# A change to a kernel

A Trainium2 kernel in raw Bass. Each change is traced through the code before it is run; then its result is given, and at the end why.

## The inputs

From the reference program:

~~~python
kernel_name = 'mk_perceiver_d1_seqx_r2_05b1f0'
~~~

The reference program's inputs, by name, type and shape:

~~~text
x: float32 [32, 32, 512]
ctx_1024: float32 [32, 257, 512]
mask_1x1xSxS2_ik0: int32 [1, 1, 32, 257]
L0_xattn_W_q: float32 [512, 512]
L0_xattn_b_q: float32 [512]
L0_xattn_W_k: float32 [512, 512]
L0_xattn_b_k: float32 [512]
L0_xattn_W_v: float32 [512, 512]
L0_xattn_b_v: float32 [512]
L0_xattn_W_o: float32 [512, 512]
L0_xattn_b_o: float32 [512]
L0_attn_Wq: float32 [512, 512]
L0_attn_Wk: float32 [512, 512]
L0_attn_Wv: float32 [512, 512]
L0_attn_Wg: float32 [512, 512]
L0_attn_bg: float32 [512]
L0_attn_Wo: float32 [512, 512]
L0_attn_bo: float32 [512]
L0_attn_ln_gamma: float32 [512]
L0_attn_ln_beta: float32 [512]
L0_ffn_W1: float32 [2048, 512]
L0_ffn_b1: float32 [2048]
L0_ffn_W2: float32 [512, 2048]
L0_ffn_b2: float32 [512]
~~~

## The kernel

This version passes the check below. Parts that the changes do not touch are left out, as marked.

~~~python
from contextlib import ExitStack
import numpy as np
import concourse.bass as bass
from concourse import mybir
ALU = mybir.AluOpType
ACT = mybir.ActivationFunctionType
AX_X = mybir.AxisListType.X
F32 = mybir.dt.float32
F32R = mybir.dt.float32r
BF16 = mybir.dt.bfloat16
I32 = mybir.dt.int32
RADD = bass.bass_isa.ReduceOp.add
P = 128
# ... lines 14 to 19 left out
T = B * S // P
SPT = P // S
FF = 2048
FC = FF // P
# ... lines 24 to 30 left out
def build_block(nc, x, ctx_t, last_t, mask, ident, decay,
                w_xq, w_xk, w_xv, w_xo, w_q, w_k, w_v, w_g, w_o, w_1, w_2,
                b_xq, b_xk, b_xv, b_xo, b_g, b_o, gamma, beta, b_1, b_2, last_values, out):
    with ExitStack() as stack:
# ... lines 35 to 39 left out
        def sem(name):
            return stack.enter_context(nc.semaphore(name))
        K = 1024
        X = sb("X", [T, D], F32, 0)
        w1q = sb("w1q", [C, FF], BF16, 16 * K)
        w2q = sb("w2q", [FC, D], BF16, 32 * K)
# ... lines 46 to 71 left out
        R = U + 80 * K
        END = 229344 - BASE
        wk, wv = pair("wk", [C, D], U), pair("wv", [C, D], U + 16 * K)
        qT = [sb(f"qT{half}", [C, 512], F32, U + (32 + 16 * half) * K) for half in range(2)]
        OT = sb("OT", [C, B * S], F32, U + 64 * K)
        row_xo = sb("row_xo", [D], F32, U + 64 * K)
        xT = [pair(f"xT{half}", [C, 512], R + 16 * K * half) for half in range(2)]
# ... lines 79 to 105 left out
        row_b1 = sb("row_b1", [FF], F32, U)
# ... lines 107 to 116 left out
        h_sb, hq = sb("h_sb", [FF], F32, R + 48 * K), sb("hq", [FF], BF16, R + 56 * K)
        hqT = sb("hqT", [FC, P], BF16, R + 60 * K)
        yq, yqT = sb("yq", [D], BF16, R + 74 * K), sb("yqT", [C, P], BF16, R + 75 * K)
        assert R + 76 * K <= END
        bank = [stack.enter_context(nc.psum_tensor(f"bank{i}", [P, 512], F32)) for i in range(8)]
        bank_b = {i: bank[i][:, :].bitcast(BF16) for i in (0, 5, 6)}
        x_landed, ident_landed, small_landed = (
            [sem(f"x{k}_landed") for k in range(T // 2)], sem("ident_landed"), sem("small_landed"))
        stage_landed = [sem("stage0_landed"), sem("stage1_landed")]
        weights_high, weights_low = sem("weights_high"), sem("weights_low")
        placed_landed = {"v": sem("v_landed"), "g": sem("g_landed")}
        placed_high, placed_low, b1_landed = sem("placed_high"), sem("placed_low"), sem("b1_landed")
        inputs_set, exponents_set, residual_biased = sem("inputs_set"), sem("exponents_set"), sem("residual_biased")
        x_stats, x_moments, x_veps, x_rstd = sem("x_stats"), sem("x_moments"), sem("x_veps"), sem("x_rstd")
        x_scaled, x_turned, xT_high, xT_low = sem("x_scaled"), sem("x_turned"), sem("xT_high"), sem("xT_low")
        last_projected, last_kept, last_stored = sem("last_projected"), sem("last_kept"), sem("last_stored")
        q_projected, q_kept = sem("q_projected"), sem("q_kept")
        context_landed, context_high, context_split = sem("context_landed"), sem("context_high"), sem("context_split")
        last_landed, queries_picked = [sem("last0_landed"), sem("last1_landed")], sem("queries_picked")
        keys_projected, keys_kept = sem("keys_projected"), sem("keys_kept")
        values_projected, values_kept = sem("values_projected"), sem("values_kept")
        scores_ready, scores_masked, exps_ready = sem("scores_ready"), sem("scores_masked"), sem("exps_ready")
        sums_inverted, mixed_summed = sem("sums_inverted"), sem("mixed_summed")
        probs_turned, probs_kept = sem("probs_turned"), sem("probs_kept")
        last_weighed, mixed, mixed_kept = sem("last_weighed"), sem("mixed"), sem("mixed_kept")
        mixed_turned, OT_kept = sem("mixed_turned"), sem("OT_kept")
        ffn_landed = [sem("ffn0_landed"), sem("ffn1_landed")]
        ffn_summed, ffn_step, ffn_scaled = sem("ffn_summed"), sem("ffn_step"), sem("ffn_scaled")
        o_high, o_low, o_projected, o_added = sem("o_high"), sem("o_low"), sem("o_projected"), sem("o_added")
        rows_landed = sem("rows_landed")
        t_stats, t_moments, t_veps, t_rstd = sem("t_stats"), sem("t_moments"), sem("t_veps"), sem("t_rstd")
        t_scaled, t_turned, tT_high, tT_low = sem("t_scaled"), sem("t_turned"), sem("tT_high"), sem("tT_low")
        t_projected, qkv_kept = sem("t_projected"), sem("qkv_kept")
        gates_biased, tanh_ready, gates_ready = sem("gates_biased"), sem("tanh_ready"), sem("gates_ready")
        qk_turned, tqT_kept, tkT_kept = sem("qk_turned"), sem("tqT_kept"), sem("tkT_kept")
        s_ready, s_decayed, retained = sem("s_ready"), sem("s_decayed"), sem("retained")
        rT_kept, r_turned = sem("rT_kept"), sem("r_turned")
        r_stats, r_moments, r_veps, r_rstd = sem("r_stats"), sem("r_moments"), sem("r_veps"), sem("r_rstd")
        r_scaled, r_shifted, r_gated = sem("r_scaled"), sem("r_shifted"), sem("r_gated")
        g_turned, gT_high, gT_low = sem("g_turned"), sem("gT_high"), sem("gT_low")
        r_projected, r_added, t_rebiased = sem("r_projected"), sem("r_added"), sem("t_rebiased")
        y_stats, y_moments, y_veps, y_rstd = sem("y_stats"), sem("y_moments"), sem("y_veps"), sem("y_rstd")
        y_scaled, y_step, y_rounded, y_ready = sem("y_scaled"), sem("y_step"), sem("y_rounded"), sem("y_ready")
        y_turned, yT_kept = sem("y_turned"), sem("yT_kept")
# ... lines 161 to 167 stand in the diff
        def later(n):
            return not isinstance(n, int) or n >= 1
        def hold(dve, place, signal, value):
            dve.wait_ge(signal, value)
            dve.memset(carrier[:, place:place + 1], 0.0)
        def chunked(w):
            return w.rearrange("(c p) n -> p c n", p=P)
        def product(pe, to, left, right):
            for c in range(C):
                for i, j in ((0, 0), (0, 1), (1, 0)):
                    last = pe.matmul(to, left(i, c), right(j, c), start=(c == 0 and i + j == 0),
                                     stop=(c == C - 1 and i == 1))
            return last
        staged_weights = [(w_xq, wxq), (w_xk, wk), (w_xv, wv), (w_xo, wxo)] + [
            (w, wt[n]) for w, n in ((w_q, "q"), (w_k, "k"), (w_o, "o"))]
        small = [(bxq[:, :], b_xq), (bxk[:, :], b_xk), (bxv[:, :], b_xv),
                 (lastT[:, :, :], last_t.rearrange("c p b -> p c b")),
                 (row_xo[:, :], b_xo.unsqueeze(0).broadcast_to([P, D]))]
        small += [(mask_i[S * j:S * (j + 1), :], mask) for j in range(HG)]
        tail_rows = [(dec[:, :, :, :], decay)]
        tail_rows += [(r[:, :], v.unsqueeze(0).broadcast_to([P, D])) for r, v in (
            (row_gamma, gamma), (row_beta, beta), (row_bg, b_g), (row_bo, b_o), (row_b2, b_2))]
        def staged_ready(eng, n):
            eng.wait_ge(stage_landed[n % 2], 16 * (n // 2 + 1))
        O_BANK = (0, 1, 7)
# ... lines 193 to 198 stand in the diff
                if n >= 2:
                    sp.wait_ge(weights_low, n - 1)
                    if n == 4:
                        sp.wait_ge(last_projected, 1)
                sp.dma_start(stage[n % 2][:, :, :], chunked(staged_weights[n][0])).then_inc(stage_landed[n % 2], 16)
            def load_tokens(k):
                part = slice(2 * k, 2 * k + 2)
                sp.dma_start(X[:, part, :], x.rearrange("(t p) d -> p t d", p=P)[:, part, :]).then_inc(x_landed[k], 16)
            load_tokens(0)
            load_tokens(1)
            load_weight(0)
            load_tokens(2)
            load_tokens(3)
            load_weight(1)
            load_weight(2)
            sp.wait_ge(inputs_set, 2)
            sp.dma_start(raw[:, :, 0:KEYS], ctx_t[:, :, 0, :].rearrange("c p k -> p c k")).then_inc(context_landed, 16)
            sp.wait_ge(last_kept, 2 * C - 1)
            sp.dma_start(last_values, vlast[0:B, :].rearrange("b (j w) -> b j w", j=HG)).then_inc(last_stored, 16)
            sp.wait_ge(last_stored, 16)
            def load_last(b, par):
                sp.dma_start(v_last[par][:, :, :],
                             last_values[bass.ds(b, 1), :, :].rearrange("b j w -> (b j) w").unsqueeze(1).broadcast_to(
                                 [HG, S, C * DH])).then_inc(last_landed[par], 16)
            load_last(0, 0)
            def load(b, par):
                sp.wait_ge(context_split, b)
                sp.dma_start(raw[:, :, 0:KEYS],
                             ctx_t[:, :, bass.ds(b, 1), :].rearrange("c p b k -> p c (b k)")).then_inc(context_landed, 16)
                if later(b - 1):
                    sp.wait_ge(last_weighed, b - 1)
                load_last(b, par)
            load(1, 1)
            with sp.Fori(1, B // 2) as i:
                load(2 * i, 0)
                load(2 * i + 1, 1)
            sp.wait_ge(ffn_step, 24)
            load_weight(3)
            load_weight(4)
            sp.wait_ge(queries_picked, B)
            for w, n in ((w_v, "v"), (w_g, "g")):
                sp.dma_start(placed[n][:, :, :], chunked(w)).then_inc(placed_landed[n], 16)
            load_weight(5)
            load_weight(6)
            sp.wait_ge(OT_kept, B)
            for dst, src in tail_rows:
# ... lines 245 to 253 stand in the diff
            def turn_x(t):
                pe.wait_ge(x_scaled, t + 1)
                if t >= 2:
                    pe.wait_ge(xT_low, t - 1)
                for c in range(C):
                    last = pe.transpose(bank[t % 2][:, c * P:(c + 1) * P], xn[:, t % 2, c * P:(c + 1) * P], idf[:, :])
                last.then_inc(x_turned, 1)
            def project_queries(n):
                half, g = n // C, n % C
                if g == 0:
                    pe.wait_ge(xT_low, (half + 1) * C)
                if n >= C:
                    pe.wait_ge(q_kept, n - C + 1)
                product(pe, bank[4 + n % 4][:, :], lambda i, c: wxq[i][:, c, g * P:(g + 1) * P],
                        lambda j, c: xT[half][j][:, c, :]).then_inc(q_projected, 1)
            pe.wait_ge(ident_landed, 16)
            for t in range(C):
                turn_x(t)
            pe.wait_ge(weights_low, 1)
            for k in range(2):
                project_queries(k)
                turn_x(4 + 2 * k)
                turn_x(5 + 2 * k)
            project_queries(2)
            project_queries(3)
            pe.wait_ge(small_landed, 16 * len(small))
            project_queries(4)
            project_queries(5)
            staged_ready(pe, 2)
            for c in range(C):
                last = pe.matmul(bank[3][0:B, :], lastT[:, c, :], stage[0][:, c, :], start=(c == 0), stop=(c == C - 1))
            last.then_inc(last_projected, 1)
            project_queries(6)
            project_queries(7)
            pe.wait_ge(weights_low, 3)
            def project_keys(b, par):
                pe.wait_ge(context_split, b + 1)
                for m in range(C):
                    if m == 0 and later(b):
                        pe.wait_ge(keys_kept, 4 * b)
                    if m in (1, 2) and later(b):
                        pe.wait_ge(values_kept, 2 * b - 2 + m)
                    if m == 3:
# ... lines 297 to 299 left out
            def project_values(b, par, half):
                pe.wait_ge(keys_kept, 4 * b + 2 + half)
                product(pe, bank[1 + half][:, :], lambda i, c: ctxs[par][i][:, c, half * P:(half + 1) * P],
# ... lines 303 to 313 left out
            def turn(b):
                pe.wait_ge(exps_ready, 4 * b + 4)
                for half in range(2):
                    for g in range(C):
                        last = pe.transpose(bank[4 + half][:, g * P:(g + 1) * P],
                                            probs[:, g, half * P:(half + 1) * P], idf[:, :])
                    last.then_inc(probs_turned, 1)
            def mix(b, par):
                pe.wait_ge(probs_kept, 2 * b + 2)
                pe.wait_ge(values_kept, 2 * b + 2)
                if later(b):
                    pe.wait_ge(OT_kept, b)
                for g in range(C):
                    for half in range(2):
                        for j in range(HG):
                            h = HG * g + (j - g) % HG
                            last = pe.matmul(bank[3][DH * j:DH * (j + 1), g * DH:(g + 1) * DH],
                                             pT[:, half, g, j * S:(j + 1) * S], vals[:, par, half, h * DH:(h + 1) * DH],
                                             start=(half == 0), stop=(half == 1))
# ... lines 333 to 336 left out
            def sequence(b, par):
                project_keys(b, par)
                if later(b - 1):
                    turn_mixed(b - 2)
                project_values(b, par, 0)
                if later(b):
# ... lines 343 to 345 left out
                if later(b):
# ... lines 347 to 350 left out
            with pe.Fori(1, B // 2) as i:
# ... lines 352 to 358 left out
                        lambda j, c: wxo[j][:, c, :]).then_inc(o_projected, 1)
            turn_mixed(B - 2)
            pe.wait_ge(weights_low, 4)
            pe.wait_ge(values_kept, 2 * B)
            project_output(0)
            project_output(1)
            turn(B - 1)
            project_output(2)
            mix(B - 1, 1)
            project_output(3)
            turn_mixed(B - 1)
            project_output(4)
            project_output(5)
            def turn_tokens(t):
                pe.wait_ge(t_scaled, t + 1)
                if later(t):
                    pe.wait_ge(gates_biased, t)
                for c in range(C):
                    last = pe.transpose(bank[2][:, c * P:(c + 1) * P], tn[:, c * P:(c + 1) * P], idf[:, :])
                last.then_inc(t_turned, 1)
            def project_tokens(t, n, ffn=True):
                if isinstance(t, int) and t == 0:
                    pe.wait_ge(*((weights_low, 5), (weights_low, 6), (placed_low, 1), (placed_low, 2))[n])
                    if n < 2:
                        pe.wait_ge(o_added, T - 1 + n)
                if n == 0:
                    pe.wait_ge(tT_low, t + 1)
                    if ffn:
                        pe.wait_ge(yT_kept, t - 1)
                if n == 1 and later(t):
                    pe.wait_ge(s_decayed, 4 * t)
                if n == 2 and ffn:
                    pe.wait_ge(h_biased, 4 * (t - 2) + 3)
                if n == 3 and later(t):
                    pe.wait_ge(gT_low, t)
                product(pe, bank[QKVG_BANK[n]][:, :], lambda i, c: tT[i][:, c, :],
                        lambda j, c: wt["qkvg"[n]][j][:, c, :]).then_inc(t_projected, 1)
            def turn_queries_keys(t):
                for n, source in enumerate((q_sb, k_sb)):
                    pe.wait_ge(qkv_kept, 3 * t + 1 + n)
                    for c in range(C):
                        last = pe.transpose(bank[n][:, c * P:(c + 1) * P], source[:, c * P:(c + 1) * P], idf[:, :])
                    last.then_inc(qk_turned, 1)
            def retention_scores(t, down, more):
# ... lines 403 to 410 stand in the diff
                        last = pe.matmul(bank[S_BANK[j]][:, g * P:(g + 1) * P], tkT[rows, g, :], tqT[rows, g, :],
                                         start=True, stop=True)
                        if g == C - 1:
                            last.then_inc(s_ready, 1)
            def retain(t):
                if later(t):
                    pe.wait_ge(r_added, t)
                pe.wait_ge(s_decayed, 4 * t + 4)
                for g in range(C):
                    for j in range(HG):
                        h = HG * g + j
                        last = pe.matmul(bank[4][DH * j:DH * (j + 1), g * P:(g + 1) * P],
                                         v_sb[:, h * DH:(h + 1) * DH], s_sb[:, j, g, :], start=True, stop=True)
                last.then_inc(retained, 1)
            def turn_retained(t, fed):
                if later(fed):
                    pe.wait_ge(ffn_biased, fed)
                pe.wait_ge(rT_kept, t + 1)
                for c in range(C):
                    last = pe.transpose(bank[7][:, c * P:(c + 1) * P], rT_sb[:, c, :], idf[:, :])
                last.then_inc(r_turned, 1)
            def turn_gated(t):
                pe.wait_ge(r_gated, t + 1)
                for c in range(C):
                    last = pe.transpose(bank[2][:, c * P:(c + 1) * P], r_sb[:, c * P:(c + 1) * P], idf[:, :])
                last.then_inc(g_turned, 1)
            def project_gated(t, to, ffn=True):
                pe.wait_ge(gT_low, t + 1)
                if isinstance(t, int) and t == 0:
                    pe.wait_ge(weights_low, 7)
                if ffn:
                    pe.wait_ge(h_biased, 4 * t)
                product(pe, bank[to][:, :], lambda i, c: gT[i][:, c, :],
                        lambda j, c: wt["o"][j][:, c, :]).then_inc(r_projected, 1)
            def turn_quantised(t):
                pe.wait_ge(y_ready, t + 1)
                for c in range(C):
                    last = pe.transpose(bank_b[0][:, c * P:(c + 1) * P], yq[:, c * P:(c + 1) * P], idb[:, :])
                last.then_inc(y_turned, 1)
            def feed_up(t, quarters):
                pe.wait_ge(yT_kept, t + 1)
                for n in quarters:
                    for c in range(C):
                        last = pe.matmul(bank[UP_BANK[n]][:, :], yqT[:, c, :], w1q[:, c, n * 512:(n + 1) * 512],
                                         start=(c == 0), stop=(c == C - 1))
                    last.then_inc(hidden, 1)
            def turn_hidden(t):
                for half in range(2):
                    pe.wait_ge(h_ready, 2 * t + 1 + half)
                    for c in range(FC // 2):
                        f = half * FC // 2 + c
                        last = pe.transpose(bank_b[5 + half][:, c * P:(c + 1) * P], hq[:, f * P:(f + 1) * P], idb[:, :])
                    last.then_inc(h_turned, 1)
# ... lines 464 to 470 stand in the diff
            def tail(t, back=True, down=True, more=True):
                project_tokens(t, 0, down)
                project_tokens(t, 1, down)
                if back:
                    turn_gated(t - 1)
                project_tokens(t, 2, down)
# ... lines 477 to 484 stand in the diff
                    feed_down(t - 2)
                if more:
                    turn_tokens(t + 1)
                if back:
                    turn_quantised(t - 1)
                retain(t)
                if back:
                    feed_up(t - 1, (0, 1))
                turn_retained(t, 0 if not down else t - 1 if more else t - 2)
                if back:
                    feed_up(t - 1, (2, 3))
            turn_tokens(0)
            project_output(T - 2)
            pe.wait_ge(OT_kept, B)
            project_output(T - 1)
            tail(0, back=False, down=False)
            tail(1, down=False)
            with pe.Fori(2, T - 1) as t:
                tail(t)
            tail(T - 1, more=False)
            pe.wait_ge(h_biased, 4 * (T - 2) + 2)
            turn_hidden(T - 3)
            pe.wait_ge(r_scaled, T)
            feed_down(T - 3, range(FC // 2))
            turn_gated(T - 1)
            feed_down(T - 3, range(FC // 2, FC))
            project_gated(T - 1, 1, False)
            turn_hidden(T - 2)
            feed_down(T - 2, range(FC // 2), 2)
            turn_quantised(T - 1)
            feed_down(T - 2, range(FC // 2, 3 * FC // 4), 2)
            pe.wait_ge(h_biased, 4 * (T - 1))
            feed_up(T - 1, range(4))
            feed_down(T - 2, range(3 * FC // 4, FC), 2)
            turn_hidden(T - 1)
            pe.wait_ge(ffn_biased, T - 2)
            feed_down(T - 1)
        @block.scalar
        def _(act):
            act.dma_start(idf[:, :], ident).then_inc(ident_landed, 16)
            for dst, src in small:
                act.dma_start(dst, src).then_inc(small_landed, 16)
            def split_weight(n):
# ... lines 528 to 533 left out
            def keep_queries(n):
                half, g = n // C, n % C
                act.wait_ge(q_projected, n + 1)
                act.activation(qT[half][:, g, :], bank[4 + n % 4][:, :], ACT.Identity,
# ... lines 538 to 570 left out
            def keep_values(b, par, half):
                act.wait_ge(values_projected, 2 * b + half + 1)
                act.activation(vals[:, par, half, :], bank[1 + half][:, :], ACT.Copy).then_inc(values_kept, 1)
            def keep_turned(b):
                for half in range(2):
                    act.wait_ge(probs_turned, 2 * b + half + 1)
                    act.activation(pT[:, half, :, :], bank[4 + half][:, :].rearrange("p (g n) -> p g n", g=C), ACT.Copy).then_inc(probs_kept, 1)
            def sequence(b, par):
                if later(b):
# ... lines 580 to 582 left out
                if later(b):
# ... lines 584 to 588 left out
                if later(b):
# ... lines 590 to 598 left out
            with act.Fori(1, C + 1) as i:
# ... lines 600 to 603 left out
            with act.Fori(C + 1, B // 2 - 1) as i:
# ... lines 605 to 607 left out
            act.wait_ge(queries_picked, B)
            split_weight(3)
            sequence(B - 1, 1)
            def tokens_high(t):
                act.wait_ge(t_turned, t + 1)
                act.activation(tT[0][:, :, :], bank[2][:, :].rearrange("p (c n) -> p c n", c=C), ACT.Copy).then_inc(tT_high, 1)
            def output_high(k):
                part = slice(256 * k, 256 * k + 256)
                if k == T // 2 - 1:
                    act.wait_ge(OT_kept, B)
                act.activation(oT[0][:, :, part], OT[:, :, part], ACT.Copy).then_inc(o_high, 1)
            def split_placed(n):
                act.wait_ge(placed_landed[n], 16)
                act.activation(wt[n][0][:, :, :], placed[n][:, :, :], ACT.Copy).then_inc(placed_high, 1)
            act.wait_ge(keys_projected, C * B)
            act.wait_ge(OT_kept, B - 4)
            output_high(0)
            for g in range(C):
                exponentiate(B - 1, g)
            output_high(1)
            output_high(2)
            keep_turned(B - 1)
            act.wait_ge(values_projected, 2 * B)
            split_weight(4)
            output_high(3)
            split_placed("v")
            tokens_high(0)
            act.wait_ge(o_low, T // 2)
            split_weight(5)
            act.wait_ge(mixed, B)
            split_placed("g")
            def keep_projected(t, n):
                act.wait_ge(t_projected, 4 * t + n + 1)
                act.activation((q_sb, k_sb, v_sb)[n][:, :], bank[QKVG_BANK[n]][:, :], ACT.Copy).then_inc(qkv_kept, 1)
            def keep_queries_keys(t):
                for n, (to, kept) in enumerate(((tqT, tqT_kept), (tkT, tkT_kept))):
                    act.wait_ge(qk_turned, 2 * t + n + 1)
                    act.activation(to[:, :, :], bank[n][:, :].rearrange("p (c n) -> p c n", c=C), ACT.Copy).then_inc(kept, 1)
            def activate_hidden(t, n):
                act.wait_ge(h_biased, 4 * t + n + 1)
                part = h_sb[:, n * 512:(n + 1) * 512]
                act.activation(part, part, ACT.Gelu).then_inc(h_active, 1)
            def gated_high(t):
                act.wait_ge(g_turned, t + 1)
# ... lines 652 to 658 stand in the diff
                act.wait_ge(y_turned, t + 1)
                act.activation(yqT[:, :, :], bank_b[0][:, 0:D].rearrange("p (c n) -> p c n", c=C), ACT.Copy).then_inc(yT_kept, 1)
            def tail(t, back=True, down=True, more=True):
                if down:
                    for n in range(4):
                        activate_hidden(t - 2, n)
                keep_projected(t, 0)
                keep_projected(t, 1)
                if back:
# ... lines 668 to 676 stand in the diff
                    tokens_high(t + 1)
                if back:
                    keep_quantised(t - 1)
                act.wait_ge(retained, t + 1)
                act.activation(rT_sb[:, :, :], bank[4][:, :].rearrange("p (g n) -> p g n", g=C), ACT.Copy).then_inc(rT_kept, 1)
            act.wait_ge(o_projected, T)
            split_weight(6)
            tail(0, back=False, down=False)
            tail(1, down=False)
            with act.Fori(2, T - 1) as t:
                tail(t)
            tail(T - 1, more=False)
            activate_hidden(T - 2, 0)
            activate_hidden(T - 2, 1)
            keep_hidden(T - 3, 0)
            keep_hidden(T - 3, 1)
            activate_hidden(T - 2, 2)
            activate_hidden(T - 2, 3)
            gated_high(T - 1)
            keep_hidden(T - 2, 0)
            keep_hidden(T - 2, 1)
            keep_quantised(T - 1)
            for n in range(4):
                activate_hidden(T - 1, n)
            keep_hidden(T - 1, 0)
            keep_hidden(T - 1, 1)
        @block.gpsimd
        def _(pool):
            pool.memset(minus_half[:, :], -0.5).then_inc(exponents_set, 1)
            pool.memset(minus_one[:, :], -1.0).then_inc(exponents_set, 1)
            pool.memset(eps_ln[:, :], ATT_EPS).then_inc(exponents_set, 1)
            pool.memset(eps_retention[:, :], RET_EPS).then_inc(exponents_set, 1)
            pool.wait_ge(exponents_set, 4)
            def invert_deviation(norm, eps, n, n_moments, moments, veps, rstd, t):
                _, mom, ve, rs = norm
                pool.wait_ge(moments, n_moments)
                pool.tensor_tensor(ve[:, 0:n], mom[:, 0:n, 1], eps[:, 0:n], ALU.add).then_inc(veps, 1)
                pool.wait_ge(veps, t + 1)
                pool.tensor_tensor(rs[:, 0:n], ve[:, 0:n], minus_half[:, 0:n], ALU.pow).then_inc(rstd, 1)
            for k in range(T // 2):
                part = [v[:, 2 * k:2 * k + 2] for v in x_norm]
                invert_deviation(part, eps_ln, 2, 2 * k + 2, x_moments, x_veps, x_rstd, k)
            pool.wait_ge(small_landed, 16 * len(small))
# ... lines 720 to 723 left out
            def pick_queries(b, par, half):
                if later(b - 1):
                    pool.wait_ge(scores_ready, 4 * (b - 1))
                pool.tensor_copy(qs[par][:, :, :],
                                 qT[half][:, :, bass.ds(b * S - 512 * half, S)]).then_inc(queries_picked, 1)
# ... lines 729 to 740 left out
            def scale_weights():
                steps = (
# ... lines 743 to 745 left out
                    lambda: pool.tensor_scalar(w_scale[:, :], w_total[:, :], 1.0 / (FF * D), QUANT_EPS, ALU.mult, ALU.max),
# ... lines 747 to 774 left out
            for n in range(8, 16):
                half = (2 * n - 6) // 16
                pick_queries(2 * n - 6, 0, half)
                quantise_chunk(n, lambda: pick_queries(2 * n - 5, 1, half))
            with pool.Fori(13, B // 2) as i:
# ... lines 780 to 796 left out
            with pool.Fori(1, T - 1) as t:
# ... lines 798 to 802 left out
        def _(dve):
# ... lines 804 to 827 left out
            def split_context(b, par):
                dve.wait_ge(context_landed, 16 * b + 16)
                if later(b - 1):
# ... lines 831 to 870 left out
            def mask_scores(b, g):
                if g == 0 and later(b):
# ... lines 873 to 880 left out
            def weigh_last(b, par, nth):
                dve.wait_ge(last_landed[par], 16 * nth + 16)
                if later(b):
# ... lines 884 to 900 left out
            def sequence(b, par, nth, more=True):
                if later(b):
                    for g in range(C):
                        mask_scores(b - 1, g)
                if later(b):
                    invert_sums(b - 1)
                if later(b - 1):
                    keep_output(b - 2)
                if more:
# ... lines 910 to 912 left out
                if later(b):
# ... lines 914 to 917 left out
            with dve.Fori(1, B // 2 - 1) as i:
# ... lines 919 to 921 left out
            sequence(B - 1, 1, B // 2 - 1, more=False)
# ... lines 923 to 983 left out
                dve.tensor_scalar(scales[:, 1:2], scales[:, 0:1], QUANT_EPS, 1.0 / QB, ALU.max, ALU.mult).then_inc(step, 1)
                dve.wait_ge(step, 4 * n + 2)
                dve.reciprocal(scales[:, 2:3], scales[:, 1:2]).then_inc(step, 1)
                dve.tensor_scalar(scales[:, 3:4], scales[:, 1:2], w_scale[:, weight:weight + 1], None, ALU.mult).then_inc(step, 1)
                dve.wait_ge(step, 4 * n + 4)
            def measure_normed(t):
                moments_of(tile(t), y_norm, y_stats, y_moments, t + 1, 5)
            def quantise_tokens(t):
                dve.wait_ge(y_rstd, t + 1)
                dve.tensor_scalar(y_sb[:, :], tile(t), y_norm[1][:, 0, 0:1], y_norm[3][:, 0:1],
                                  ALU.subtract, ALU.mult).then_inc(y_scaled, 1)
                dve.wait_ge(y_scaled, t + 1)
                dve.tensor_reduce(y_quant[:, 0:1], y_sb[:, :], AX_X, ALU.max, apply_absolute_value=True).then_inc(y_step, 1)
                quantiser(y_quant, y_step, t, 0)
                dve.tensor_scalar(y_sb[:, :], y_sb[:, :], y_quant[:, 2:3], ROUND, ALU.mult, ALU.add).then_inc(y_rounded, 1)
                dve.wait_ge(y_rounded, t + 1)
                dve.tensor_scalar(yq[:, :], y_sb[:, :], ROUND, QB, ALU.subtract, ALU.min).then_inc(y_ready, 1)
            def bias_hidden(t, n):
                part = slice(n * 512, (n + 1) * 512)
                dve.wait_ge(hidden, 4 * t + n + 1)
                dve.scalar_tensor_tensor(out=h_sb[:, part], in0=bank[UP_BANK[n]][:, :], scalar=y_quant[:, 3:4],
                                         in1=row_b1[:, part], op0=ALU.mult, op1=ALU.add).then_inc(h_biased, 1)
            def gate(t):
                dve.wait_ge(t_projected, 4 * t + 4)
                dve.tensor_tensor(z_sb[:, :], bank[QKVG_BANK[3]][:, :], row_bg[:, :], ALU.add).then_inc(gates_biased, 1)
            def finish_gate(t):
                dve.wait_ge(tanh_ready, t + 1)
                dve.scalar_tensor_tensor(out=z_sb[:, :], in0=th_sb[:, :], scalar=1.0, in1=z_sb[:, :],
                                         op0=ALU.add, op1=ALU.mult).then_inc(gates_ready, 1)
            def decay_scores(t):
                for j in range(HG):
                    dve.wait_ge(s_ready, 4 * t + j + 1)
                    dve.tensor_tensor(s_sb[:, j, :, :], bank[S_BANK[j]][:, :].rearrange("p (c n) -> p c n", c=C),
                                      dec[:, j, :, :], ALU.mult).then_inc(s_decayed, 1)
            def measure_part(t, n, parts):
                size = FF // parts
                dve.wait_ge(h_active, 4 * t + (n + 1) * 4 // parts)
                dve.tensor_reduce(h_max[:, n:n + 1], h_sb[:, n * size:(n + 1) * size], AX_X, ALU.max,
                                  apply_absolute_value=True).then_inc(h_measured, 1)
            def scale_hidden(t, parts, measured, scales):
                dve.wait_ge(h_measured, measured)
                dve.tensor_reduce(scales[:, 0:1], h_max[:, 0:parts], AX_X, ALU.max).then_inc(h_step, 1)
                quantiser(scales, h_step, t, 1)
            def quantise_hidden(t, half, scales=h_quant):
# ... lines 1028 to 1033 stand in the diff
                moments_of(bank[7][:, :], r_norm, r_stats, r_moments, t + 1, 6)
                dve.wait_ge(r_moments, t + 1)
                dve.scalar_tensor_tensor(out=r_sb[:, :], in0=bank[7][:, :], scalar=r_norm[1][:, 0, 0:1],
                                         in1=row_gamma[:, :], op0=ALU.subtract, op1=ALU.mult).then_inc(r_scaled, 1)
            def gate_retained(t):
                dve.wait_ge(r_rstd, t + 1)
                dve.wait_ge(r_scaled, t + 1)
                dve.scalar_tensor_tensor(out=r_sb[:, :], in0=r_sb[:, :], scalar=r_norm[3][:, 0:1],
                                         in1=row_beta[:, :], op0=ALU.mult, op1=ALU.add).then_inc(r_shifted, 1)
                dve.wait_ge(r_shifted, t + 1)
                dve.wait_ge(gates_ready, t + 1)
                dve.tensor_tensor(r_sb[:, :], r_sb[:, :], z_sb[:, :], ALU.mult).then_inc(r_gated, 1)
            def add_forward(t, part=h_sb[:, 0:D], scales=h_quant, place=7):
                dve.wait_ge(ffn_projected, t + 1)
                dve.scalar_tensor_tensor(out=part, in0=bank[place][:, :], scalar=scales[:, 3:4],
                                         in1=row_b2[:, :], op0=ALU.mult, op1=ALU.add).then_inc(ffn_biased, 1)
                dve.wait_ge(ffn_biased, t + 1)
                dve.tensor_tensor(tile(t), tile(t), part, ALU.add).then_inc(out_ready, 1)
                dve.wait_ge(out_ready, t + 1)
            def gated_low(t):
                dve.wait_ge(gT_high, t + 1)
                dve.scalar_tensor_tensor(out=gT[1][:, :, :], in0=bank[2][:, :].rearrange("p (c n) -> p c n", c=C),
                                         scalar=0.5, in1=gT[0][:, :, :].bitcast(F32), op0=ALU.mult,
                                         op1=ALU.subtract).then_inc(gT_low, 1)
            def add_retained(t, place):
                dve.wait_ge(r_projected, t + 1)
                dve.wait_ge(t_rebiased, t + 1)
                dve.tensor_tensor(tile(t), tile(t), bank[place][:, :], ALU.add).then_inc(r_added, 1)
                hold(dve, 7, r_added, t + 1)
            def tail(t, back=True, down=True, more=True):
                if back:
                    scale_retained(t - 1)
                if down:
                    bias_hidden(t - 2, 0)
                if back:
                    gate_retained(t - 1)
                if down:
                    for n in range(1, 4):
                        bias_hidden(t - 2, n)
                if down:
                    measure_part(t - 2, 0, 2)
                    measure_part(t - 2, 1, 2)
                    scale_hidden(t - 2, 2, 2 * (t - 2) + 2, h_quant)
                if back:
                    gated_low(t - 1)
                if down:
                    quantise_hidden(t - 2, 0)
                    quantise_hidden(t - 2, 1)
                if more:
                    measure_tokens(t + 1)
                if back:
                    add_retained(t - 1, 4)
                    measure_normed(t - 1)
                if more:
                    scale_tokens(t + 1)
                if back:
                    quantise_tokens(t - 1)
                gate(t)
                decay_scores(t)
                if down and more:
                    add_forward(t - 2)
                finish_gate(t)
                if more:
                    tokens_low(t + 1)
            dve.wait_ge(o_added, T)
            dve.wait_ge(rows_landed, 16 * len(tail_rows))
            tail(0, back=False, down=False)
            dve.wait_ge(b1_landed, 16)
            tail(1, down=False)
            with dve.Fori(2, T - 1) as t:
                tail(t)
            tail(T - 1, more=False)
            dve.wait_ge(h_ready, 2 * (T - 2))
            bias_hidden(T - 2, 0)
            bias_hidden(T - 2, 1)
            scale_retained(T - 1)
            gate_retained(T - 1)
            bias_hidden(T - 2, 2)
            bias_hidden(T - 2, 3)
            measure_part(T - 2, 0, 4)
            measure_part(T - 2, 1, 4)
            gated_low(T - 1)
# ... lines 1116 to 1122 stand in the diff
            quantise_hidden(T - 2, 1, last_quant)
            quantise_tokens(T - 1)
            add_forward(T - 3, part=r_sb[:, :])
            dve.wait_ge(h_ready, 2 * (T - 1))
            for n in range(4):
                bias_hidden(T - 1, n)
            for n in range(4):
                measure_part(T - 1, n, 4)
            scale_hidden(T - 1, 4, 2 * (T - 2) + 8, h_quant)
            quantise_hidden(T - 1, 0)
            quantise_hidden(T - 1, 1)
            add_forward(T - 2, part=r_sb[:, :], scales=last_quant, place=2)
            add_forward(T - 1, part=r_sb[:, :])
def shape_constants():
    ident = np.eye(P, dtype=np.float32)
    gammas = 1.0 - 2.0 ** (-5.0 - np.arange(H, dtype=np.float64))
    s, t = np.meshgrid(np.arange(P), np.arange(P), indexing="ij")
    seen = (s // S == t // S) & (t >= s)
    decay = np.where(seen[None], gammas[:, None, None] ** np.maximum(t - s, 0)[None], 0.0) / np.sqrt(float(DH))
    decay = decay.reshape(C, HG, P, P).transpose(2, 1, 0, 3)
    return ident, np.ascontiguousarray(decay.astype(np.float32))
def layout(inputs):
    f = {n: np.asarray(a) for n, a in inputs.items()}
    ident, decay = shape_constants()
    ctx = f["ctx_1024"]
    def by_place(a):
        heads = a.reshape(C, HG, DH, -1)
        return np.stack([np.stack([heads[g, (p - g) % HG] for g in range(C)]) for p in range(HG)]).reshape(D, -1)
    turned = ctx.transpose(2, 0, 1).reshape(C, P, B, KEYS)
    arrays = {
        "x": f["x"].reshape(B * S, D), "ctx_t": turned, "last_t": turned[:, :, :, KEYS - 1],
        "mask": f["mask_1x1xSxS2_ik0"].reshape(S, KEYS), "ident": ident, "decay": decay,
        "w_xq": f["L0_xattn_W_q"], "w_xk": f["L0_xattn_W_k"], "w_xv": f["L0_xattn_W_v"], "w_xo": by_place(f["L0_xattn_W_o"]),
        "w_q": f["L0_attn_Wq"], "w_k": f["L0_attn_Wk"], "w_v": f["L0_attn_Wv"], "w_g": f["L0_attn_Wg"],
        "w_o": f["L0_attn_Wo"], "w_1": f["L0_ffn_W1"].T, "w_2": f["L0_ffn_W2"].T,
        "b_xq": f["L0_xattn_b_q"].reshape(C, P).T, "b_xk": f["L0_xattn_b_k"].reshape(C, P).T,
        "b_xv": by_place(f["L0_xattn_b_v"]).reshape(C, P).T, "b_xo": f["L0_xattn_b_o"], "b_g": f["L0_attn_bg"],
        "b_o": f["L0_attn_bo"], "gamma": f["L0_attn_ln_gamma"], "beta": f["L0_attn_ln_beta"],
        "b_1": f["L0_ffn_b1"], "b_2": f["L0_ffn_b2"],
    }
    return {n: np.ascontiguousarray(a) for n, a in arrays.items()}
def kernel(**inputs):
    import concourse.bacc as bacc
    from concourse.bass_utils import run_bass_kernel_spmd
# ... lines 1167 to 1175 left out
~~~

## The check

Each version is built for the chip and then run in the instruction-level simulator with its race detector on. The run must end, and the outputs must be finite and agree with the reference within bounds. A version can fail by a data race, a semaphore race, a deadlock, NaN or inf, wrong values, a read of memory that it has not written, or a refusal by the build. The simulator fills memory that was never written with NaN and refuses most reads of bytes that still belong to an earlier tile. The race detector takes semaphore waits and drains, with what follows from them, as order. Queue order serves between TensorE's matmuls and transposes, except in the row-tile case below; on another engine it does not order a compute instruction's write after an earlier compute instruction's read, whatever the distance. It also counts as data races, when nothing orders them, two engines on one PSUM bank and 32-partition quadrant, reads included; two matmuls from different row tiles of one tiling mode into one bank and quadrant; and two Pool instructions in which different Q7 cores both read or both write the same 16 partitions, the cores being counted from each operand's start partition. A wait on an engine's compute instruction covers its earlier compute instructions. Most reads of SBUF or PSUM bytes last written under another tensor's name are refused, padding included.

## Change 1, to the kernel above

~~~diff
--- before.py
+++ after.py
@@ -161,7 +161,7 @@
         hidden, h_biased, h_active = sem("hidden"), sem("h_biased"), sem("h_active")
         h_step, h_rounded, h_ready = sem("h_step"), sem("h_rounded"), sem("h_ready")
         h_measured = sem("h_measured")
-        h_turned, hT_kept = sem("h_turned"), sem("hT_kept")
+        h_turned, hT_kept, hT_landed = sem("h_turned"), sem("hT_kept"), sem("hT_landed")
         ffn_projected, ffn_biased, out_ready, stored = (
             sem("ffn_projected"), sem("ffn_biased"), sem("out_ready"), sem("stored"))
         block = stack.enter_context(nc.Block())
@@ -193,6 +193,7 @@
         QKVG_BANK = (0, 1, 3, 2)
         S_BANK = (5, 6, 3, 1)
         UP_BANK = (5, 6, 3, 4)
+        TURNED = T - 3
         @block.sync
         def _(sp):
             def load_weight(n):
@@ -245,9 +246,22 @@
                 sp.dma_start(dst, src).then_inc(rows_landed, 16)
             sp.wait_ge(o_projected, T)
             sp.dma_start(row_b1[:, :], b_1.unsqueeze(0).broadcast_to([P, FF])).then_inc(b1_landed, 16)
-            with sp.Fori(0, T) as t:
+            def turn_hidden(t):
+                if later(t):
+                    sp.wait_ge(ffn_projected, t)
+                for half in range(2):
+                    sp.wait_ge(h_ready, 2 * t + 1 + half)
+                    sp.dma_start_transpose(hqT[:, half * FC // 2:(half + 1) * FC // 2, :],
+                                           hq[:, half * FF // 2:(half + 1) * FF // 2]).then_inc(hT_landed, 16)
+            def store(t):
                 sp.wait_ge(out_ready, t + 1)
                 sp.dma_start(out[bass.ds(t * P, P), :], X[:, bass.ds(t, 1), :].rearrange("p t d -> p (t d)")).then_inc(stored, 16)
+            turn_hidden(0)
+            with sp.Fori(1, TURNED) as t:
+                turn_hidden(t)
+                store(t - 1)
+            with sp.Fori(TURNED - 1, T) as t:
+                store(t)
             sp.wait_ge(stored, 16 * T)
         @block.tensor
         def _(pe):
@@ -403,8 +417,6 @@
                 pe.wait_ge(tqT_kept, t + 1)
                 pe.wait_ge(tkT_kept, t + 1)
                 pe.wait_ge(qkv_kept, 3 * t + 3)
-                if down and more:
-                    pe.wait_ge(hT_kept, 2 * (t - 2) + 2)
                 for g in range(C):
                     for j in range(HG):
                         rows = slice(DH * j, DH * (j + 1))
@@ -464,7 +476,10 @@
             def feed_down(t, chunks=range(FC), to=7):
                 for f in chunks:
                     if f % (FC // 2) == 0:
-                        pe.wait_ge(hT_kept, 2 * t + 1 + f // (FC // 2))
+                        if isinstance(t, int) and t >= TURNED:
+                            pe.wait_ge(hT_kept, 2 * (t - TURNED) + 1 + f // (FC // 2))
+                        else:
+                            pe.wait_ge(hT_landed, 32 * t + 16 + 16 * (f // (FC // 2)))
                     last = pe.matmul(bank[to][:, :], hqT[:, f, :], w2q[:, f, :], start=(f == 0), stop=(f == FC - 1))
                 if chunks[-1] == FC - 1:
                     last.then_inc(ffn_projected, 1)
@@ -477,8 +492,6 @@
                 if back:
                     project_gated(t - 1, 4, down)
                 turn_queries_keys(t)
-                if down and more:
-                    turn_hidden(t - 2)
                 project_tokens(t, 3, down)
                 retention_scores(t, down, more)
                 if down and more:
@@ -652,7 +665,7 @@
                 act.activation(gT[0][:, :, :], bank[2][:, :].rearrange("p (c n) -> p c n", c=C), ACT.Copy,
                                scale=0.5).then_inc(gT_high, 1)
             def keep_hidden(t, half):
-                act.wait_ge(h_turned, 2 * t + half + 1)
+                act.wait_ge(h_turned, 2 * (t - TURNED) + half + 1)
                 act.activation(hqT[:, half * FC // 2:(half + 1) * FC // 2, :],
                                bank_b[5 + half][:, :].rearrange("p (c n) -> p c n", n=P), ACT.Copy).then_inc(hT_kept, 1)
             def keep_quantised(t):
@@ -668,9 +681,6 @@
                     gated_high(t - 1)
                 keep_projected(t, 2)
                 keep_queries_keys(t)
-                if down and more:
-                    keep_hidden(t - 2, 0)
-                    keep_hidden(t - 2, 1)
                 act.wait_ge(gates_biased, t + 1)
                 act.activation(th_sb[:, :], z_sb[:, :], ACT.Tanh, scale=0.5).then_inc(tanh_ready, 1)
                 if more:
@@ -1028,6 +1038,8 @@
                 part = slice(half * FF // 2, (half + 1) * FF // 2)
                 dve.tensor_scalar(h_sb[:, part], h_sb[:, part], scales[:, 2:3], ROUND, ALU.mult, ALU.add).then_inc(h_rounded, 1)
                 dve.wait_ge(h_rounded, 2 * t + half + 1)
+                if half == 0 and later(t) and not (isinstance(t, int) and t > TURNED):
+                    dve.wait_ge(hT_landed, 32 * t)
                 dve.tensor_scalar(hq[:, part], h_sb[:, part], ROUND, QB, ALU.subtract, ALU.min).then_inc(h_ready, 1)
             def scale_retained(t):
                 dve.wait_ge(r_turned, t + 1)
@@ -1116,7 +1128,7 @@
             measure_part(T - 2, 2, 4)
             measure_part(T - 2, 3, 4)
             scale_hidden(T - 2, 4, 2 * (T - 2) + 4, last_quant)
-            dve.wait_ge(h_turned, 2 * (T - 2))
+            dve.wait_ge(h_turned, 2)
             quantise_hidden(T - 2, 0, last_quant)
             add_retained(T - 1, 1)
             measure_normed(T - 1)
~~~

### Trace

1. The diff, hunk by hunk.
- Semaphores: `hT_landed` is added.
- Constants: `TURNED = T - 3`.
- Sync queue: `turn_hidden` issues two `dma_start_transpose` per tile from `hq` into `hqT`, each adding 16 to `hT_landed`. The store loop is split in two.
- `retention_scores`: the wait on `hT_kept` goes.
- `feed_down`: waits on `hT_landed` for early tiles, and on a rebased `hT_kept` for late ones.
- TensorE `tail`: `turn_hidden(t - 2)` goes (banks 5 and 6).
- ScalarE: `keep_hidden` has a rebased `h_turned` count, and its two calls in `tail` go.
- VectorE: `quantise_hidden` gains `wait_ge(hT_landed, 32 * t)` before half 0. The late `h_turned` wait becomes 2.

2. Sizes. `OT` has B*S columns, and `qT` has two halves of 512, so B*S = 1024, T = 8 and TURNED = 5. `hq` is bf16 [128, 2048]; `hqT` is bf16 [128, 16, 128]. One transpose moves [128, 1024] to [128, 8, 128].

3. Which tiles go where? TensorE used to turn tiles 0 to 4 in tails 2 to 6, and tiles 5, 6, 7 after the loop. Sync now does `turn_hidden(0)`, then t = 1..4 with `store(0..3)`, then stores 4..7. That gives tiles 0 to 4 by DMA and eight stores, matching `stored` at 16*T. Nothing is missed.

4. Rebased counts. For tile 5 TensorE raises `h_turned` to 1, 2, and `keep_hidden(5, half)` waits 1, 2. Tile 6 waits 3, 4 and tile 7 waits 5, 6. `feed_down(5)` waits `hT_kept` 1 and 2, and `feed_down(7)` waits 5 and 6. The late VectorE wait `h_turned >= 2` means tile 5 has been turned before tile 6 overwrites `hq`. These counts agree.

5. Is `hq` overwritten under a DMA? `quantise_hidden(t, 0)` waits `hT_landed >= 32 * t`, the full total of tiles 0..t-1. For t = 0 in the register loop it waits for 0. For t = 5, in `tail(T - 1)`, it waits 160 = 32*5. Half 1 follows on VectorE after that wait. Since each is a full total, no later transpose can contribute: tile t's transposes need `h_ready` 2t+1. Closed.

6. Is `hqT` overwritten under a reader? Sync waits `ffn_projected >= t` before tile t, so `feed_down(t - 1)` has finished. For tile 5 ScalarE writes `hqT` after `h_turned`, raised by TensorE after `feed_down(4)`, which itself waited for all of `hT_landed` up to 160. That orders both the reads and the DMA writes.

7. Banks 5 and 6 after the removed `hT_kept` wait. In tail t, `retention_scores` writes banks 5, 6, 3 and 1. The earlier contents are `feed_up(t - 2)`, read by `bias_hidden(t - 2, n)`. `project_gated(t - 1, 4, down)` waits `h_biased` at 4*(t-1), all four of tile t-2, before that. The ScalarE reader of the banks is gone with the block. Later `retain(t)` waits `s_decayed` at 4t+4 before `feed_up` reuses them. Closed. The first reuse by tile 5's `turn_hidden` is after the printed `h_biased` wait at 4*(T-2)+2, which covers banks 5 and 6.

8. Bank 7: `feed_down(t - 2)` writes where `scale_retained(t - 1)` reads. The wait on `hT_landed` follows `h_ready` of tile t-2, and VectorE raises that after `scale_retained(t - 1)` in its tail. Order still reaches TensorE through Sync and the DMA.

9. ScalarE after the removed calls: `th_sb` is written after `gates_biased` t+1, raised after `finish_gate(t - 1)`. `rT_sb` is written after `retained` t+1, after `turn_retained(t - 1)` on TensorE. Neither leaned on `keep_hidden`.

10. Deadlock? Sync at `turn_hidden(t)` needs `ffn_projected` t and `h_ready` 2t+2. TensorE needs `hT_landed` of the same tile only. VectorE needs `hT_landed` of the preceding tile. No engine waits for an output store before the end, so `turn_hidden(t)` ahead of `store(t - 1)` delays only the store. No cycle.

11. Legality of the transposes: the issuer is Sync, a hardware-descriptor queue; the dtype is 2 bytes; 128 partitions; the destination is SBUF; starts are at R + 60K and R + 62K (half offset 2048 bytes). All meet the Trainium skill's DMA page constraints. Only one stream transposes, so the corruption hazard between streams is absent. The element mapping `hqT[p, c, n] = hq[n, 128c + p]` is what a blocked transpose should give; the helper's handling of a 3-D output is not printed.

12. Now the intermediate count. Sync does for tile t:
`sp.wait_ge(h_ready, 2 * t + 1 + half)` then `dma_start_transpose(...).then_inc(hT_landed, 16)`, for half 0 and half 1, with no wait on the first one's completion. TensorE does `pe.wait_ge(hT_landed, 32 * t + 16 + 16 * (f // (FC // 2)))`. For t = 0 the waits are 16 at f = 0 and 32 at f = 8.

13. Can the wait for 16 be met by something other than half 0? Half 1 is issued once `h_ready` reaches 2, which VectorE reaches two operations over 1024 columns after half 0. Nothing makes half 1 wait for half 0's landing or for TensorE's wait. A DMA has about 2 µs fixed cost, so both are plausibly in flight. The Trainium skill's DMA page says a DMA's 16 is made of separate increments by engines finishing independently, that completion is not FIFO per issuing queue, and that two in-flight DMAs on one semaphore let an intermediate wait pass before the first has landed. So `hT_landed >= 16` can be met by a mixture of half 0 and half 1 while `hqT[:, 0:8, :]` is incomplete.

14. Does another order close it? Before its f = 0 matmul TensorE waits for nothing else tied to half 0's landing. Full totals (32t + 32 and 32 * t on VectorE) are sound; only 32t + 16 is not. The same holds for each t = 0..4. Elsewhere in the printed code, DMAs in flight together either have separate semaphores (`stage_landed[n % 2]`, `last_landed[par]`, `x_landed[k]`) or are awaited by full total (`small_landed`, `rows_landed`), so the passing version gives no counterexample.

15. Weighing: buffers, banks, counts and progress close. The one fault is the intermediate wait on `hT_landed` shared by two unordered transposing DMAs, first met at tile 0 in tail 2. It is a wait that different increments can meet, so the expected report is a semaphore race, not a wrong value. The lesser uncertainties are the transpose helper's acceptance of the 3-D output and whether the detector separates two DMAs of one queue.

Verdict before the run: it fails with a semaphore race (chance of passing: 19 in 100).

### Result

The version failed with a semaphore race.

~~~text
SemaphoreRace: PE (I-1606) waits for semaphore $216 hT_landed >= 16, which can be met by SP (I-252) (incremented it to 16) and also by SP (I-254) (incremented it to 32): on hardware the wait may pass after either.
~~~

## Trying a fix

Steps 12 to 14 found this fault. PE's I-1606 is the wait for 16 on `hT_landed` ($216); SP's I-254, half 1's transpose, is issued with no order after I-252, half 0's. Ordering half 1 behind half 0's landing makes 32 * t + 16 exact for every tile.

~~~diff
--- before.py
+++ after.py
@@ -252,4 +252,6 @@
                 for half in range(2):
                     sp.wait_ge(h_ready, 2 * t + 1 + half)
+                    if half == 1:
+                        sp.wait_ge(hT_landed, 32 * t + 16)
                     sp.dma_start_transpose(hqT[:, half * FC // 2:(half + 1) * FC // 2, :],
                                            hq[:, half * FF // 2:(half + 1) * FF // 2]).then_inc(hT_landed, 16)
~~~

Half 1 is now issued only after all 16 increments of half 0, so its increment is ordered after those that TensorE's wait counts. Earlier tiles contribute exactly 32 * t, and the next tile waits for `ffn_projected`. The new wait needs only an already issued DMA, so it adds no cycle and no semaphore. What remains is a fault that the race hid, above all the element order of the transpose with its 3-D output. Chance of passing: 77 in 100.

The patched version passed the check.

The run confirms that holding half 1 until half 0 has landed removes the ambiguity, and that the transpose's 3-D output, left open in the forecast, gives values within bounds. It does not show behaviour on a chip, where the patched version was not run. The patch cures the fault but adds more order than needed: the two halves' transposes can no longer overlap. A semaphore per half, with both TensorE's and VectorE's waits changed, would be another place to mend.

## Why change 1 failed

The deciding rule is that an increment which a wait does not count, but which could help to meet it, must be ordered after that wait, or after the increments that it counts. The Trainium skill's DMA page gives the reason for DMAs: their engines finish independently. Before the change ScalarE raised `hT_kept` for both halves in its program order. A chip could be harmed: the f = 0..7 matmuls can read `hqT` columns that have not landed (not run).

The trace in hindsight. The forecast of the trace was right, and steps 12 to 14 decided it. The split in step 14, full totals sound and the intermediate count not, agrees with the message.

The counts in step 4 hold when recounted.

Step 11 left the 3-D output of the transpose open, and step 15 the detector's treatment of two DMAs on one queue. The message settles the second. The patched version, which keeps the call's operands, settles that build and simulator accept the first and that the values agree. Step 2's T = 8 was inferred from the `qT` halves, as the line for B and S is left out.

To carry over. When work moves to DMAs that share a semaphore, check every wait whose count the increments of a later DMA could help to meet: unless the later DMA is held until that wait has passed or until the earlier DMA has landed, wait for the full total or give each DMA that may be in flight its own semaphore.
